# A change to a kernel

A Trainium2 kernel in raw Bass. Each change is traced through the code before it is run; then its result is given, and at the end why.

## The inputs

The reference program's inputs, by name, type and shape:

~~~text
x: float32 [32, 64, 1024]
itok_B_0_15: int32 [32]
L0_cond_weights: float32 [16, 64, 64]
L0_ffn_w_gate: float32 [8, 341, 128]
L0_ffn_w_up: float32 [8, 341, 128]
L0_ffn_w_down: float32 [8, 128, 341]
~~~

## The kernel

This version passes the check below. Parts that the changes do not touch are left out, as marked.

~~~python
import itertools
from contextlib import ExitStack
import concourse.bass as bass
from concourse import mybir
ALU = mybir.AluOpType
ACT = mybir.ActivationFunctionType
F32 = mybir.dt.float32
F16 = mybir.dt.float16
BF16 = mybir.dt.bfloat16
I32 = mybir.dt.int32
AX = mybir.AxisListType
P = 128
TOK = 256
# ... lines 14 to 17 left out
G2 = (-1, 1)
T2 = (-1, 1)
def octonion_signs():
    s = {(0, 0): 1}
    for i in range(1, 8):
        s[0, i] = 1
        s[i, 0] = 1
        s[i, i] = -1
    for a, b, c in TRIPLES:
        for x, y in ((a, b), (b, c), (c, a)):
            s[x, y] = 1
            s[y, x] = -1
    return [[s[i ^ k, i] for i in range(8)] for k in range(8)]
RHO = (1, 1, 1, 1, 1, 1, 1, -1)
# ... lines 32 to 37 left out
def plan():
    e = octonion_signs()
    part, q, pr, r = {}, {}, {}, {}
    for K in range(4):
# ... lines 42 to 65 left out
    for K in range(4):
        for h in range(2):
            total = {}
            def add(w, f, i):
                for j, s in w:
                    total[j, i] = total.get((j, i), 0) + s * f
# ... lines 72 to 83 left out
            assert {x: v for x, v in total.items() if v} == {(i ^ k, i): e[k][i] for i in range(8)}
    return q, pr, r
def down_plan():
    e = octonion_signs()
    corr = {}
    for h in range(2):
        for v in range(2):
            for K in range(4):
                for p in range(4):
                    j = K ^ p
                    given = RHO[K + 4 * h] * KAPPA[p + 4 * v] * F_SIGN[h, v][j] * sum(
                        parity(K & r) * parity(j & r) * parity(p & r) for r in range(4)) // 4
                    if given != e[K + 4 * h][p + 4 * v]:
                        assert (h, v, p) not in corr
                        corr[h, v, p] = (K, weight((j + 4 * (h ^ v), 8 * e[K + 4 * h][p + 4 * v])))
            assert sorted(corr[h, v, p][0] for p in range(4)) == [0, 1, 2, 3]
    return corr
def build(nc, x, cond, cond_w, w_gate, w_up, w_down, out, count):
    NB, C, D = x.shape
    NQ = w_gate.shape[1]
    NT = NB * C // TOK
    BPT = TOK // C
    assert D == 8 * P and 2 * C == P and w_gate.shape == w_up.shape == w_down.shape == (P, NQ, 8, P)
# ... lines 107 to 126 stand in the diff
    Y_PIECES = [slice(0, 4), slice(4, 8), slice(8, 14)]
    NY = len(Y_PIECES)
    wq, wpr, wr = plan()
    corr = down_plan()
# ... lines 131 to 133 left out
    order += [both(j, -1, -1) for j in range(1, 4)] + [both(j, -1, 1) for j in range(1, 4)]
    order += [weight((1, 1), (4, 1)), weight((6, 1), (7, 1)), weight((1, -1), (4, 1)), weight((6, 1), (7, -1))]
    order += [weight((4, 1)), weight((7, 1)), weight((4, -1))]
# ... lines 137 to 142 stand in the diff
    with ExitStack() as ctx:
        def sb(name, shape, dt):
# ... lines 145 to 151 stand in the diff
        y_f = sb("y_f", [P, NOP, TOK], F32)
        y_sq = sb("y_sq", [P, 8, TOK], BF16)
        h_op = sb("h_op", [P, NC, 2, 2, TOK], F16)
        z_op = sb("z_op", [P, NR, 2, 4, TOK], F16)
        h_f = sb("h_f", [P, NC, 2, TOK], F32)
        h_pairs = sb("h_pairs", [P, 2, 2, TOK], F32)
        z_f = sb("z_f", [P, 4, TOK], F32)
        x_in = sb("x_in", [P, SUB, D], F32)
        o_sb = sb("o_sb", [P, SUB, D], F32)
        cond_bd = sb("cond_bd", [P, SUB, P], F32)
        q_sb = sb("q_sb", [P, 2, TOK], F32)
        pu_sb = sb("pu_sb", [P, 2, 2, TOK], F32)
        p_sb, u_sb = pu_sb[:, 0], pu_sb[:, 1]
        ud_sb = sb("ud_sb", [P, SUB, 2, 2, P], F32)
        wd_sb = sb("wd_sb", [P, SUB, 2, 2, 2, P], F32)
        ident = sb("ident", [P, P], F16)
        ones = sb("ones", [P, P], F32)
        minus_ident = sb("minus_ident", [P, P], F16)
        ones_bf = sb("ones_bf", [P, P], BF16)
        idx_sb = sb("idx_sb", [1, NB], I32)
        small = sb("small", [P, 64], F32)
        ps = ctx.enter_context(nc.psum_tensor("ps", [P, 8, 512], F32))
        h_op_f32 = h_op[:].rearrange("p a b c t -> p (a b c t)").bitcast(F32)
# ... lines 175 to 189 left out
        scale = [col(7), col(8), col(9)]
# ... lines 191 to 209 left out
        def gate_scale(T):
            return of_tile(T, 7)
        def up_scale(T):
            return of_tile(T, 8)
        def down_scale(T):
            return of_tile(T, 9)
        Q_BANK, Y_BANK = 6, 7
        def bank_r(s, m):
            return ps[:, 3 * s + m, :].rearrange("p (h t) -> p h t", h=2)
# ... lines 219 to 224 stand in the diff
        bank_norm = ps[:, Y_BANK, 0:TOK]
        def totals(m):
            return ps[:, Y_BANK, TOK:TOK + 1] if m == 2 else ps[:, 3 + m, 0:NQ]
        bank_mix = ps[:, Y_BANK, :].rearrange("p (r o) -> p r o", r=4)
        def down_banks(s):
            return {"c0": ps[:, 3 * s, :].rearrange("p (k o) -> p k o", k=4),
                    "c1": ps[:, 3 * s + 1, :].rearrange("p (k o) -> p k o", k=4),
                    "u0": ps[:, 3 * s + 2, :].rearrange("p (r h o) -> p r h o", r=2, h=2),
                    "u1": ps[:, Q_BANK + s, :].rearrange("p (r h o) -> p r h o", r=2, h=2)}
        gate_loaded = [sem(f"gate_loaded_{w}") for w in range(NQ)]
        up_loaded = [sem(f"up_loaded_{w}") for w in range(NQ)]
# ... lines 236 to 247 left out
        total_ready = sem("total_ready")
        scale_ready = sem("scale_ready")
        fixed_scales = sem("fixed_scales")
# ... lines 251 to 256 stand in the diff
        y_done = sem("y_done")
        y_copied = sem("y_copied")
        y_squared = sem("y_squared")
# ... lines 260 to 265 left out
        q_copied = sem("q_copied")
        pr_done = sem("pr_done")
        gate_done = sem("gate_done")
        up_done = sem("up_done")
        p_ready = sem("p_ready")
        g_ready = sem("g_ready")
        u_ready = sem("u_ready")
        silu_ready = sem("silu_ready")
        h_ready = sem("h_ready")
# ... lines 275 to 280 stand in the diff
        z_ready_dve = sem("z_ready_dve")
        z_hi_ready = sem("z_hi_ready")
        z_lo_ready = sem("z_lo_ready")
# ... lines 284 to 288 left out
        w_added = sem("w_added")
        o_mixed = sem("o_mixed")
        o_ready = sem("o_ready")
# ... lines 292 to 300 stand in the diff
                    (slice(a, a + 1), signs[a]) for a in range(2)]
# ... lines 302 to 309 stand in the diff
            for r in range(4):
                r1, r0 = divmod(r, 2)
                terms = []
                for a in range(2):
                    first = 4 * (h ^ v) + 2 * a
                    sign = f[2 * a] * (1, parity(r1))[a]
                    other = parity(r0) if f[2 * a] == f[2 * a + 1] else -parity(r0)
                    terms += [(first, sign), (first + 1, sign * other)]
                mixes[h, v, r] = sorted(terms, key=lambda t: -t[1])
        MIXES = [(w, h, v) for w in range(NQ) for h, v in F_SIGN]
        assert len(MIXES) == len(MIX_AT)
        def back_to_outputs(eng, s, r0):
            o = o_sb[:, s, :].rearrange("p (h a b o) -> p h a b o", h=2, a=2, b=2)
            for h in range(2):
                for k0 in range(2):
                    signs = [RHO[4 * h + 2 * k1 + k0] * parity(k0 & r0) for k1 in range(2)]
                    k1_runs = [(slice(0, 2), signs[0])] if signs[0] == signs[1] else [
                        (slice(k1, k1 + 1), signs[k1]) for k1 in range(2)]
                    for k1, sign in k1_runs:
                        dst = o[:, h, k1, k0, :]
                        last = eng.tensor_tensor(dst, dst, wd_sb[:, s, k1, r0, h, :],
                                                 ALU.add if sign > 0 else ALU.subtract)
# ... lines 332 to 346 left out
        def _(sp):
# ... lines 348 to 355 left out
            def rows(T, s):
                return slice(T * TOK + s * P, T * TOK + (s + 1) * P)
            def load_residual(T, s):
                if T > 0:
                    sp.wait_ge(out_stored[s], 16 * T)
                sp.dma_start(o_sb[:, s, :], xr[rows(T, s), :]).then_inc(residual_loaded[s], 16)
            def store(T, s):
                sp.wait_ge(o_ready, SUB * T + s + 1)
                sp.dma_start(outr[rows(T, s), :], o_sb[:, s, :]).then_inc(out_stored[s], 16)
# ... lines 365 to 376 left out
            sp.wait_ge(down_c_ready, len(corr))
# ... lines 378 to 388 left out
            for h in range(2):
                cols = slice(h * D // 2, (h + 1) * D // 2)
                sp.wait_ge(c_added, SUB * NT + h)
                sp.dma_start(outr[rows(NT - 1, 1), cols], o_sb[:, 1, cols]).then_inc(out_stored[1], 16)
            for s in range(SUB):
                sp.wait_ge(out_stored[s], 16 * (NT + s))
        @block.gpsimd
        def _(pool):
# ... lines 397 to 402 left out
            for dst, value in ((ident, 1.0), (minus_ident, -1.0)):
                pool.affine_select(out=dst[:], in_=dst[:], compare_op=ALU.not_equal, fill=value, base=0,
                                   pattern=[[-1, P]], channel_multiplier=1).then_inc(ident_set, 1)
            def signed_add(dst, a, b, sign):
                return pool.tensor_tensor(dst, a, b, ALU.add if sign > 0 else ALU.subtract)
            def sum_y(T):
# ... lines 409 to 411 left out
                for lo, hi in ((0, 1), (1, 2), (2, 4)):
                    signed_add(y_f[:, 8 + lo:8 + hi], y_f[:, lo:hi], y_f[:, 4 + lo:4 + hi], TAU[lo]
                               ).then_inc(y_summed, 1)
                pool.wait_ge(y_summed, 5 * T + 3)
                for b in range(2):
                    signed_add(y_f[:, 12 + b], y_f[:, 8 + 2 * b], y_f[:, 9 + 2 * b], T2[b]
                               ).then_inc(y_summed, 1)
            assert TAU[2] == TAU[3]
# ... lines 420 to 425 stand in the diff
                pool.wait_ge(pairs_ready, n + 1)
                if k > 0:
# ... lines 428 to 435 stand in the diff
                if T > 0:
                    for s in range(SUB):
                        back(pool, T - 1, s)
                if T == 0:
                    pool.wait_ge(slots_built[1], NQ * NBUILD)
# ... lines 441 to 447 left out
                if T + 1 < NT:
                    sum_y(T + 1)
                for k in range(2, NR - 1):
                    round_of_z(T, k)
            back(pool, NT - 1, 0)
        @block.scalar
        def _(act):
            def copy_y(T, r):
# ... lines 456 to 458 left out
                act.activation(y_f[:, 2 * r:2 * r + 2, :], bank_y(T, r), ACT.Copy).then_inc(y_copied, 1)
# ... lines 460 to 462 left out
            def y_hi(T):
                act.wait_ge(scales_set, NS * T + 5)
                if T > 0:
                    act.wait_ge(pr_done, NC * T)
                    act.wait_ge(up_done, NC * T)
                for i, ops in enumerate(Y_PIECES):
                    if i == NY - 1:
                        act.wait_ge(y_summed, 5 * T + 5)
                    act.activation(y_op[:, ops, 0, :], y_f[:, ops], ACT.Copy, scale=y_up(T)
                                   ).then_inc(y_hi_ready, 1)
            def split_h(T, c):
                n, s = NC * T + c, c % 2
                act.wait_ge(h_ready, n + 1)
                if T > 0 and c == 0:
                    act.wait_ge(down_u_done, SUB * T)
# ... lines 478 to 489 stand in the diff
                else:
                    act.wait_ge(z_ready, (NR - 1) * T + k + 1)
                if T == 0 and k % 2 == 0:
                    for m in range(2):
# ... lines 494 to 500 stand in the diff
                if (c, half) in Y_AT_FIRST:
# ... lines 502 to 518 stand in the diff
                n = SUB * T + s
                act.wait_ge(down_u_done, n + 1)
                act.wait_ge(scales_set, NS * (T + 1))
                if T > 0:
                    act.wait_ge(wd_ready, n - 1)
                act.activation(ud_sb[:, s], down_banks(s)["u1"], ACT.Copy, scale=down_scale(T)).then_inc(ud_ready, 1)
            def mix_out(i):
                w, h, v = MIXES[i]
                act.wait_ge(down_mixed, i + 1)
                act.activation(down_u[:, w, v, :, h, :], bank_mix, ACT.Copy).then_inc(down_u_ready, 1)
            def sum_abs(n, src, size, dst):
                if n > 0:
                    act.wait_ge(abs_summed, n)
                act.activation(junk[:, 0:size], src, ACT.Abs, accum_out=dst).then_inc(abs_summed, 1)
            def sum_abs_of(m, w):
                act.wait_ge((gate_loaded, up_loaded)[m][w], 16)
                sum_abs(NQ * m + w, raw[m][w].rearrange("p j o -> p (j o)"), raw_n, abs_sum[m][:, w:w + 1])
            for w in range(NQ):
# ... lines 537 to 542 left out
            act.activation(warm, ones[:, 0:1], ACT.Silu)
            for w in range(NQ):
# ... lines 545 to 547 left out
            for w in range(NQ - 1):
# ... lines 549 to 551 left out
            sum_abs(2 * NQ - 1, raw_down_at, NQ * raw_n, abs_sum[2])
            corr_list = list(corr.items())
            per_chunk = -(-len(corr_list) // len(CORR_AFTER))
            for T in range(NT):
                for c in range(NC):
                    chunk(T, c)
                    if T == 0 and c in CORR_AFTER:
                        act.wait_ge(tern_ready[2], NQ)
                        i = per_chunk * CORR_AFTER.index(c)
                        for (h, v, p), (_, ((j, eight),)) in corr_list[i:i + per_chunk]:
                            act.activation(down_c[:, :, v, p, h, :], tern_down[:, :, j, :], ACT.Copy,
# ... lines 563 to 568 stand in the diff
                split_h(T, NC - 1)
                if T + 1 < NT:
                    y_hi(T + 1)
                for k in range(len(Z_LO_AFTER), NR):
# ... lines 573 to 576 left out
        def _(dve):
            def signed_add(dst, a, b, sign):
                return dve.tensor_tensor(dst, a, b, ALU.add if sign > 0 else ALU.subtract)
            def scales(m):
                dve.wait_ge(totals_ready, m + 1)
                src = totals(m)
                if m < 2:
                    dve.tensor_reduce(total[m], src, AX.X, ALU.add).then_inc(total_ready, 1)
                    dve.wait_ge(total_ready, m + 1)
                    src = total[m]
                for dst, f in ((scale[m], 1.0), (half[m], 0.5), (minus_half[m], -0.5)):
                    dve.tensor_scalar(dst, src, f / count, None, ALU.mult).then_inc(scale_ready, 1)
            def scales_of_ffn():
                dve.wait_ge(scale_ready, 6)
                dve.tensor_scalar(bound_scale, scale[0], scale[1], float(D), ALU.mult, ALU.mult).then_inc(
                    fixed_scales, 1)
                dve.tensor_scalar(up_top, scale[1], TOP_H, None, ALU.mult).then_inc(fixed_scales, 1)
            def scale_of_down():
                dve.wait_ge(scale_ready, 9)
                dve.tensor_scalar(down_top, scale[2], 0.25 / TOP_H, None, ALU.mult).then_inc(fixed_scales, 1)
            def ternary(m, w, dst, src, n):
                dve.wait_ge(scale_ready, 3 * (m + 1))
                dve.tensor_scalar(dst, src, minus_half[m], None, ALU.is_lt).then_inc(compared, 1)
                dve.wait_ge(compared, n + 1)
                dve.scalar_tensor_tensor(out=dst, in0=src, scalar=half[m], in1=dst, op0=ALU.is_gt,
# ... lines 602 to 619 stand in the diff
                scale_down(T)
            def y_scales(T):
                n = NS * T
# ... lines 623 to 628 left out
                dve.tensor_scalar(y_down(T), y_pow(T), SQRT_SHIFT / TOP_Y, 2.0 ** -64, ALU.mult, ALU.max
# ... lines 630 to 632 left out
                dve.tensor_scalar(gate_scale(T), y_down(T), scale[0], None, ALU.mult).then_inc(scales_set, 1)
            def h_scales(T):
                n = NS * T
                dve.wait_ge(fixed_scales, 2)
                dve.tensor_scalar(h_bound(T), y_norm2(T), bound_scale, 2.0 ** -100, ALU.mult, ALU.max
# ... lines 638 to 644 left out
                dve.tensor_scalar(up_scale(T), y_down(T), up_top, h_up(T), ALU.mult, ALU.mult
                                  ).then_inc(scales_set, 1)
            def scale_down(T):
                dve.wait_ge(fixed_scales, 3)
                dve.tensor_scalar(down_scale(T), h_pow(T), down_top, None, ALU.mult).then_inc(scales_set, 1)
            def y_lo(T, pieces=range(NY)):
                dve.wait_ge(scales_set, NS * T + 5)
                for i in pieces:
                    ops = Y_PIECES[i]
                    dve.wait_ge(y_hi_ready, NY * T + i + 1)
                    dve.scalar_tensor_tensor(out=y_op[:, ops, 1, :], in0=y_f[:, ops], scalar=y_up(T),
                                             in1=y_op[:, ops, 0, :], op0=ALU.mult, op1=ALU.subtract
                                             ).then_inc(y_ready, 1)
            def h_lo(T, c):
# ... lines 659 to 669 stand in the diff
                pair_up(signed_add, NR - 1, pu_sb).then_inc(pairs_ready_dve, 1)
                dve.wait_ge(pairs_ready_dve, T + 1)
                signed_add(z_dve[:, 0:2], pu_sb[:, 0], pu_sb[:, 1], 1)
                signed_add(z_dve[:, 2:4], pu_sb[:, 0], pu_sb[:, 1], -1).then_inc(z_ready_dve, 1)
            def add_p(dst, bank, m, K):
                pm = p_sb[:, m:m + 1, :]
                if GAM[K] > 0:
# ... lines 677 to 693 stand in the diff
                add_p(bank_r(s, 0), bank_r(s, 0), 0, K).then_inc(g_ready, 1)
                dve.wait_ge(up_done, n + 1)
                if n > 0:
                    dve.wait_ge(h_ready, n)
                add_p(u_sb[:], bank_r(s, 1), 1, K).then_inc(u_ready, 1)
                if c == 0:
                    dve.wait_ge(scales_set, NS * T + 9)
                dve.wait_ge(silu_ready, n + 1)
                dve.wait_ge(u_ready, n + 1)
                dve.scalar_tensor_tensor(out=bank_r(s, 0), in0=u_sb[:], scalar=up_scale(T), in1=bank_r(s, 0),
                                         op0=ALU.mult, op1=ALU.mult).then_inc(h_ready, 1)
            def add_down(T, s, halves=(0, 1)):
# ... lines 706 to 708 left out
                dve.wait_ge(down_c_done, n + 1 + (halves[0] if T == NT - 1 else 0))
                o = o_sb[:, s, :].rearrange("p (h k o) -> p h k o", h=2, k=4)
                for h in halves:
                    last = dve.scalar_tensor_tensor(out=o[:, h], in0=down_banks(s)[f"c{h}"], scalar=down_scale(T),
                                                    in1=o[:, h], op0=ALU.mult, op1=ALU.add)
                last.then_inc(c_added, 1)
            def mix_down(T, s):
# ... lines 716 to 720 left out
                for k1 in range(2):
                    last = dve.scalar_tensor_tensor(out=wd_sb[:, s, k1], in0=down_banks(s)["u0"],
                                                    scalar=down_scale(T), in1=ud_sb[:, s], op0=ALU.mult,
                                                    op1=ALU.subtract if k1 else ALU.add)
                last.then_inc(wd_ready, 1)
# ... lines 726 to 732 left out
            dve.wait_ge(up_loaded[NQ - 1], 16)
# ... lines 734 to 743 left out
            for T in range(NT):
                for c in range(NC):
# ... lines 746 to 750 left out
                    if T == 0:
# ... lines 752 to 754 left out
                            build_table(*TABLE_AFTER[c])
                        if c in DOWN_AFTER:
                            w = DOWN_AFTER[c]
                            ternary(2, w, tern_down[:, w], raw_down[w], next(n_tern))
                    if T == 0 and c == SCALES_AFTER_FIRST:
                        scales_of_tile(1)
# ... lines 761 to 767 stand in the diff
                for k in range(len(Z_LO_AFTER), NR):
                    z_lo(T, k)
                if T + 1 < NT:
                    y_lo(T + 1)
                if T + 1 < NT:
# ... lines 773 to 776 left out
            T = NT - 1
# ... lines 778 to 780 left out
            dve.wait_ge(residual_loaded[1], 16 * NT)
            dve.wait_ge(wd_ready, SUB * NT)
# ... lines 783 to 789 left out
        def _(pe):
            def sum_abs(m):
                pe.wait_ge(abs_summed, (NQ, 2 * NQ - 1, 2 * NQ)[m])
# ... lines 793 to 795 left out
            def mix(i):
# ... lines 797 to 803 left out
                for r in range(4):
                    for t, (j, sign) in enumerate(mixes[h, v, r]):
                        mm = pe.matmul(bank_mix[:, r, :], (ident if sign > 0 else minus_ident)[:], tern_down[:, w, j, :],
                                       start=(r == 0 and t == 0), stop=(t == 3), skip_group_check=True)
                mm.then_inc(down_mixed, 1)
            def y_round(T, r):
# ... lines 810 to 822 left out
                for i in range(2):
                    for s in range(SUB):
                        f = P * (2 * r + i)
                        mm = pe.matmul(bank_y(T, r)[:, i, P * s:P * s + P], x_in[:, s, f:f + P], cond_bd[:, s, :],
                                       start=True, stop=True)
                mm.then_inc(y_done, 1)
            def row_norms(T):
                pe.wait_ge(y_squared, 4 * T + 4)
# ... lines 831 to 840 stand in the diff
                K, q = CHUNKS[c]
                u = NU * T + c // 2
                if u > 0:
# ... lines 844 to 851 stand in the diff
                n, s = NC * T + c, c % 2
                if n >= 2:
# ... lines 854 to 865 stand in the diff
                    if n >= 2:
                        if m == 0:
                            pe.wait_ge(h_lo_ready, n - 1)
                            pe.wait_ge(h_copied, n - 1)
                        else:
                            pe.wait_ge(u_ready, n - 1)
# ... lines 872 to 879 stand in the diff
                    pe.wait_ge(y_ready, NY * T + 2)
                    own(T, c)
                    pe.wait_ge(y_ready, NY * T + 3)
# ... lines 883 to 896 left out
            def first_tile_at(c, half):
                if (c, half) in MIX_AT:
                    mix(MIX_AT.index((c, half)))
# ... lines 900 to 902 left out
                    row_norms(1)
            def down_c_of(w, halves=(0, 1)):
                for p in range(4):
# ... lines 906 to 917 stand in the diff
                begun = set() if first else set(names)
                ends = {bank: i for i, (bank, *_) in enumerate(products)}
                for i, (bank, place, operand, weights) in enumerate(products):
                    mm = pe.matmul(banks[bank][:, place], operand[:, P * s:P * s + P], weights,
                                   start=(bank not in begun), stop=(last and i == ends[bank]), skip_group_check=True)
                    begun.add(bank)
# ... lines 924 to 929 stand in the diff
                pe.wait_ge(p_ready, done - 1 + s)
            def last_down(T):
                n = NR * T
                down_banks_free(T, 0)
                pe.wait_ge(q_copied, NU * (T + 1))
                for w in range(2):
                    down_part(0, down_c_of(w), w == 0, False)
                    pe.wait_ge(z_lo_ready, n + 2 * w + 2)
# ... lines 938 to 942 left out
                pe.wait_ge(z_lo_ready, n + NR)
                down_part(0, down_u_of(2), False, True).then_inc(down_u_done, 1)
                down_part(1, down_u_of(2), False, True).then_inc(down_u_done, 1)
                for h in range(2):
                    for w in range(NQ):
                        mm = down_part(1, down_c_of(w, (h,)), w == 0, w == NQ - 1, (f"c{h}",))
                    mm.then_inc(down_c_done, 1)
            def down(T):
                n = SUB * T
                done = NC * (T + 1)
                if T == 0:
                    pe.wait_ge(down_c_ready, len(corr))
                    pe.wait_ge(down_u_ready, len(MIXES))
                for s in range(SUB):
                    down_banks_free(T, s)
                    if s == 0:
                        pe.wait_ge(q_copied, NU * (T + 1))
                    else:
                        pe.wait_ge(scales_set, NS * (T + 1) + 1)
                    for w in range(2):
                        down_part(s, down_c_of(w), w == 0, False)
                        pe.wait_ge(z_lo_ready, NR * T + 2 * w + 2)
                        down_part(s, down_u_of(w), w == 0, False)
                pe.wait_ge(h_lo_ready, done)
                for s in range(SUB):
                    down_part(s, down_c_of(2), False, True).then_inc(down_c_done, 1)
                pe.wait_ge(z_lo_ready, NR * (T + 1))
# ... lines 970 to 979 left out
            for T in range(NT):
                for c in range(NC):
# ... lines 982 to 986 left out
                    if 0 < T < NT - 1:
                        if c in Y_AFTER:
# ... lines 989 to 994 stand in the diff
                    last_down(T)
_INS = ["x", "itok_B_0_15", "L0_cond_weights", "L0_ffn_w_gate", "L0_ffn_w_up", "L0_ffn_w_down"]
def kernel(**inputs):
# ... lines 998 to 1001 left out
    def in_windows(a, axis):
        n = a.shape[axis]
# ... lines 1004 to 1010 stand in the diff
        inputs[name] = in_windows(_np.asarray(inputs[name]), 1).transpose(3, 1, 0, 2)
    inputs["L0_ffn_w_down"] = in_windows(_np.asarray(inputs["L0_ffn_w_down"]), 2).transpose(3, 2, 0, 1)
    nc = _bacc.Bacc("TRN2", target_bir_lowering=False, num_devices=1)
    arrays, args = {}, []
    for name in _INS:
        a = _np.ascontiguousarray(inputs[name])
        arrays[f"in_{name}_dram"] = a
        args.append(nc.dram_tensor(f"in_{name}_dram", a.shape, _mybir.dt.from_np(a.dtype), kind="ExternalInput").ap())
    args.append(nc.dram_tensor("out_dram", inputs["x"].shape, F32, kind="ExternalOutput").ap())
    build(nc, *args, count)
    r = _run(nc, [arrays], core_ids=[0])
    return r.results[0]["out_dram"]
~~~

## The check

Each version is built for the chip and then run in the instruction-level simulator with its race detector on. The run must end, and the outputs must be finite and agree with the reference within bounds. A version can fail by a data race, a semaphore race, a deadlock, NaN or inf, wrong values, a read of memory that it has not written, or a refusal by the build. The simulator fills memory that was never written with NaN and refuses most reads of bytes that still belong to an earlier tile.

## Change 1, to the kernel above

~~~diff
--- before.py
+++ after.py
@@ -107,20 +107,24 @@
     CHUNKS = [(K, w) for w in range(NQ) for K in range(4)]
     NC = len(CHUNKS)
     NU = NC // 2
+    MID, HALF, REST = 1, P // 2, P // 4
+    assert NQ == 3 and count // (8 * P) - 2 * P <= HALF + REST
+    ROWS = [P, HALF + REST, P]
     NR = 2 * NQ
     NOP = 14
     TOP_Y = float(2 ** 14)
     TOP_H = float(2 ** 14)
     SQRT_SHIFT = float(2 ** 64)
-    Y_AFTER = {1: 0, 2: 1, 4: 2, 5: 3}
-    NORM_AFTER = 7
+    Y_AFTER = {0: 0, 1: 1, 2: 2, 3: 3}
+    NORM_AFTER = 5
+    SCALES_AFTER = 8
     Y_AT_FIRST = {(1, 1): 0, (2, 1): 1, (3, 0): 2, (3, 1): 3}
     NORM_AT_FIRST = (4, 1)
     TERN_AFTER = {1: (1, 1), 3: (0, 2), 5: (1, 2)}
     TABLE_AFTER = {0: (0, 1), 2: (1, 1), 4: (0, 2), 6: (1, 2)}
     DOWN_AFTER = {0: 0, 6: 1, 7: 2}
     SCALES_AFTER_FIRST = 4
-    Z_LO_AFTER = {6: 0, 7: 1, 10: 2, 11: 3}
+    Z_LO_AFTER = {7: 0, 8: 1, 10: 2, 11: 3}
     Z_LO_AFTER_FIRST = {8: 0, 9: 1, 10: 2, 11: 3}
     CORR_AFTER = (8, 9, 10, 11)
     MIX_AT = [(c, half) for c in range(6, 12) for half in range(2)]
@@ -137,6 +141,11 @@
     slots = {w: n for n, w in enumerate(order)}
     assert set(slots) == {w[0] for w in [*wr.values(), *wpr.values()]} | set(wq.values())
     NSLOT = len(slots)
+    e_sign = octonion_signs()
+    KINDS = [[(1, 1), (1, -1), (-1, 1)], [(1, 1), (-1, -1), (-1, 1)]]
+    def direct_place(K, i):
+        j = K ^ i
+        return KINDS[j // 4].index((e_sign[K][i], e_sign[K + 4][i])), j
     NBUILD = 8
     xr = x.rearrange("b c t -> (b c) t")
     outr = out.rearrange("b c t -> (b c) t")
@@ -145,7 +154,9 @@
             return ctx.enter_context(nc.sbuf_tensor(name, shape, dt))
         def sem(name):
             return ctx.enter_context(nc.semaphore(name))
-        table = [sb("gate_table", [P, NSLOT, NQ, P], F16), sb("up_table", [P, NSLOT, NQ, P], F16)]
+        table = [sb("gate_table", [P, NSLOT, NQ - 1, P], F16), sb("up_table", [P, NSLOT, NQ - 1, P], F16)]
+        mid_table = sb("mid_table", [P, NSLOT, 2, HALF], F16)
+        direct = sb("direct", [P, 3, 8, 2, 2, REST], F16)
         down_u = sb("down_u", [P, NQ, 2, 4, 2, P], F16)
         down_c = sb("down_c", [P, NQ, 2, 4, 2, P], F16)
         y_op = sb("y_op", [P, NOP, 2, TOK], F16)
@@ -219,6 +230,12 @@
         def bank_pr(s):
             return ps[:, 3 * s + 2, :].rearrange("p (m t) -> p m t", m=2)
         bank_q = ps[:, Q_BANK, :].rearrange("p (m t) -> p m t", m=2)
+        def bank_mid(K):
+            return ps[:, (0, 3, 1, 4)[K], :].rearrange("p (h t) -> p h t", h=2)
+        def bank_mid_pr(K):
+            return ps[:, 3 * (K % 2) + 2, :].rearrange("p (i t) -> p i t", i=2)[:, K // 2]
+        def bank_rest(i):
+            return ps[:, 3 * i, :].rearrange("p (k t) -> p k t", k=2)
         def bank_y(T, r):
             n = [Y_BANK, 0, 1, 2][r] if T == 0 else Y_BANK
             return ps[:, n, :].rearrange("p (i t) -> p i t", i=2)
@@ -251,6 +268,7 @@
         compared = sem("compared")
         tern_ready = [sem("gate_tern_ready"), sem("up_tern_ready"), sem("down_tern_ready")]
         slots_built = [sem("gate_slots_built"), sem("up_slots_built")]
+        direct_built = sem("direct_built")
         down_mixed = sem("down_mixed")
         down_c_ready = sem("down_c_ready")
         down_u_ready = sem("down_u_ready")
@@ -275,6 +293,12 @@
         h_hi_ready = sem("h_hi_ready")
         h_copied = sem("h_copied")
         h_lo_ready = sem("h_lo_ready")
+        rest_done = sem("rest_done")
+        rest_silu_ready = sem("rest_silu_ready")
+        rest_h_ready = sem("rest_h_ready")
+        rest_hi_ready = sem("rest_hi_ready")
+        rest_copied = sem("rest_copied")
+        rest_lo_ready = sem("rest_lo_ready")
         pairs_ready = sem("pairs_ready")
         z_ready = sem("z_ready")
         pairs_ready_dve = sem("pairs_ready_dve")
@@ -292,9 +316,10 @@
         NS = 10
         z_dve = h_f[:, NC - 4:NC, 1, :]
         def z_of(k):
-            return z_dve if k == NR - 1 else z_f[:]
+            return z_dve if k == NR - 1 else z_f[0:ROWS[k // 2]]
         def pair_up(add, k, pairs):
             w, v = divmod(k, 2)
+            n_rows = ROWS[w]
             for r0 in range(2):
                 signs = [KAPPA[2 * a + 1 + 4 * v] * parity(r0) for a in range(2)]
                 a_runs = [(slice(0, 2), signs[0])] if signs[0] == signs[1] else [
@@ -302,8 +327,8 @@
                 for a, sign in a_runs:
                     c = 4 * w + 2 * a.start
                     n = a.stop - a.start
-                    op = add(pairs[:, a, r0, :], h_f[:, c:c + 2 * n - 1:2, v, :],
-                             h_f[:, c + 1:c + 2 * n:2, v, :], sign)
+                    op = add(pairs[0:n_rows, a, r0, :], h_f[0:n_rows, c:c + 2 * n - 1:2, v, :],
+                             h_f[0:n_rows, c + 1:c + 2 * n:2, v, :], sign)
             return op
         mixes = {}
         for (h, v), f in F_SIGN.items():
@@ -420,6 +445,8 @@
             def round_of_z(T, k):
                 n = (NR - 1) * T + k
                 pool.wait_ge(h_copied, NC * T + 4 * (k // 2) + 4)
+                if k // 2 == MID:
+                    pool.wait_ge(rest_copied, 2 * T + 2)
                 if n > 0:
                     pool.wait_ge(z_ready, n)
                 pair_up(signed_add, k, h_pairs).then_inc(pairs_ready, 1)
@@ -428,8 +455,9 @@
                     pool.wait_ge(z_lo_ready, NR * T + k)
                 elif T > 0:
                     pool.wait_ge(z_lo_ready, NR * T)
-                signed_add(z_f[:, 0:2], h_pairs[:, 0], h_pairs[:, 1], 1)
-                signed_add(z_f[:, 2:4], h_pairs[:, 0], h_pairs[:, 1], -1).then_inc(z_ready, 1)
+                z, pairs = z_of(k), h_pairs[0:ROWS[k // 2]]
+                signed_add(z[:, 0:2], pairs[:, 0], pairs[:, 1], 1)
+                signed_add(z[:, 2:4], pairs[:, 0], pairs[:, 1], -1).then_inc(z_ready, 1)
             pool.wait_ge(slots_built[0], NBUILD)
             sum_y(0)
             for T in range(NT):
@@ -478,12 +506,36 @@
                 if T == 0 and c % 4 == 0:
                     act.wait_ge(tern_ready[0], c // 4 + 1)
                     act.wait_ge(tern_ready[1], c // 4 + 1)
-                act.activation(h_op[:, c, :, 0, :], bank_r(s, 0), ACT.Copy).then_inc(h_hi_ready, 1)
+                mid = CHUNKS[c][1] == MID
+                rows = slice(0, HALF) if mid else slice(0, P)
+                bank = (bank_mid(CHUNKS[c][0]) if mid else bank_r(s, 0))[rows]
+                act.activation(h_op[rows, c, :, 0, :], bank, ACT.Copy).then_inc(h_hi_ready, 1)
                 if T > 0 and c % 4 == 0:
                     act.wait_ge(pairs_ready, (NR - 1) * (T - 1) + min(2 * (c // 4) + 2, NR - 1))
                     if c == NC - 4:
                         act.wait_ge(z_lo_ready, NR * T)
-                act.activation(h_f[:, c], bank_r(s, 0), ACT.Copy).then_inc(h_copied, 1)
+                act.activation(h_f[rows, c], bank, ACT.Copy).then_inc(h_copied, 1)
+            def rest_silu(T, i):
+                n = 2 * T + i
+                act.wait_ge(rest_done, n + 1)
+                if i == 0:
+                    act.wait_ge(g_ready, NC * T + 8)
+                else:
+                    act.wait_ge(h_ready, NC * T + 8)
+                act.activation(pu_sb[0:HALF, i], bank_rest(i)[HALF:P], ACT.Copy)
+                gate = bank_rest(i)[0:HALF]
+                act.activation(gate, gate, ACT.Silu, scale=gate_scale(T)[0:HALF]).then_inc(rest_silu_ready, 1)
+            def split_rest(T, i):
+                act.wait_ge(rest_h_ready, 2 * T + i + 1)
+                slots_of_i = slice(4 * MID + 2 * i, 4 * MID + 2 * i + 2)
+                for h in range(2):
+                    last = act.activation(h_op[HALF:HALF + REST, slots_of_i, h, 0, :],
+                                          bank_rest(i)[REST * h:REST * h + REST], ACT.Copy)
+                last.then_inc(rest_hi_ready, 1)
+                for h in range(2):
+                    last = act.activation(h_f[HALF:HALF + REST, slots_of_i, h, :],
+                                          bank_rest(i)[REST * h:REST * h + REST], ACT.Copy)
+                last.then_inc(rest_copied, 1)
             def z_hi(T, k):
                 if k == NR - 1:
                     act.wait_ge(z_ready_dve, T + 1)
@@ -494,7 +546,7 @@
                         act.wait_ge(slots_built[m], NBUILD * min(NQ, k + 2))
                     if k > 0:
                         act.wait_ge(tern_ready[2], NQ)
-                act.activation(z_op[:, k, 0], z_of(k), ACT.Copy).then_inc(z_hi_ready, 1)
+                act.activation(z_op[0:ROWS[k // 2], k, 0], z_of(k), ACT.Copy).then_inc(z_hi_ready, 1)
             def first_tile_at(c, half):
                 if (c, half) in MIX_AT:
                     mix_out(MIX_AT.index((c, half)))
@@ -502,17 +554,29 @@
                     copy_y(1, Y_AT_FIRST[c, half])
             def chunk(T, c):
                 n, u, s = NC * T + c, NU * T + c // 2, c % 2
+                K, w = CHUNKS[c]
                 if s == 0:
                     act.wait_ge(q_done, u + 1)
                     if n > 0:
                         act.wait_ge(p_ready, n)
-                    act.activation(q_sb[:], bank_q, ACT.Copy).then_inc(q_copied, 1)
-                if c > 0:
+                    if w == MID:
+                        act.activation(q_sb[:, K // 2], bank_q[:, K // 2], ACT.Copy).then_inc(q_copied, 1)
+                    else:
+                        act.activation(q_sb[:], bank_q, ACT.Copy).then_inc(q_copied, 1)
+                if c == 4 * (MID + 1):
+                    split_rest(T, 1)
+                elif c > 0:
                     split_h(T, c - 1)
                 if T == 0:
                     first_tile_at(c, 0)
                 act.wait_ge(g_ready, n + 1)
-                act.activation(bank_r(s, 0), bank_r(s, 0), ACT.Silu, scale=gate_scale(T)).then_inc(silu_ready, 1)
+                if w == MID:
+                    act.wait_ge(h_ready, n)
+                    act.activation(u_sb[0:HALF], bank_mid(K)[HALF:P], ACT.Copy).then_inc(u_ready, 1)
+                    gate = bank_mid(K)[0:HALF]
+                    act.activation(gate, gate, ACT.Silu, scale=gate_scale(T)[0:HALF]).then_inc(silu_ready, 1)
+                else:
+                    act.activation(bank_r(s, 0), bank_r(s, 0), ACT.Silu, scale=gate_scale(T)).then_inc(silu_ready, 1)
                 if T == 0:
                     first_tile_at(c, 1)
             def copy_down(T, s):
@@ -563,6 +627,11 @@
                                            scale=float(eight)).then_inc(down_c_ready, 1)
                     if 0 < T < NT - 1 and c in Y_AFTER:
                         copy_y(T + 1, Y_AFTER[c])
+                    if c == 4 * MID + 3:
+                        split_h(T, c)
+                        rest_silu(T, 0)
+                        split_rest(T, 0)
+                        rest_silu(T, 1)
                     z_after = Z_LO_AFTER if T > 0 else Z_LO_AFTER_FIRST
                     if c in z_after:
                         z_hi(T, z_after[c])
@@ -602,18 +671,30 @@
                                          op1=ALU.subtract).then_inc(tern_ready[m], 1)
             def build_table(m, w):
                 t, built = tern[m][w], slots_built[m]
+                rows = slice(0, HALF) if w == MID else slice(0, P)
                 def to(a, n):
-                    return table[m][:, a:a + n, w, :]
+                    return mid_table[:, a:a + n, m, :] if w == MID else table[m][:, a:a + n, w // 2, :]
                 dve.wait_ge(tern_ready[m], w + 1)
-                signed_add(to(0, 4), t[:, 0:4], t[:, 4:8], 1).then_inc(built, 1)
-                signed_add(to(4, 4), t[:, 0:4], t[:, 4:8], -1).then_inc(built, 1)
-                signed_add(to(14, 2), t[:, 4:7:2], t[:, 1:8:6], 1).then_inc(built, 1)
-                signed_add(to(16, 2), t[:, 4:7:2], t[:, 1:8:6], -1).then_inc(built, 1)
-                dve.tensor_scalar(to(18, 2), t[:, 4:8:3], 1.0, None, ALU.mult).then_inc(built, 1)
-                dve.tensor_scalar(to(20, 1), t[:, 4:5], -1.0, None, ALU.mult).then_inc(built, 1)
+                signed_add(to(0, 4), t[:, 0:4, rows], t[:, 4:8, rows], 1).then_inc(built, 1)
+                signed_add(to(4, 4), t[:, 0:4, rows], t[:, 4:8, rows], -1).then_inc(built, 1)
+                signed_add(to(14, 2), t[:, 4:7:2, rows], t[:, 1:8:6, rows], 1).then_inc(built, 1)
+                signed_add(to(16, 2), t[:, 4:7:2, rows], t[:, 1:8:6, rows], -1).then_inc(built, 1)
+                dve.tensor_scalar(to(18, 2), t[:, 4:8:3, rows], 1.0, None, ALU.mult).then_inc(built, 1)
+                dve.tensor_scalar(to(20, 1), t[:, 4:5, rows], -1.0, None, ALU.mult).then_inc(built, 1)
                 dve.wait_ge(built, NBUILD * w + 2)
                 dve.tensor_scalar(to(8, 3), to(1, 3), -1.0, None, ALU.mult).then_inc(built, 1)
                 dve.tensor_scalar(to(11, 3), to(5, 3), -1.0, None, ALU.mult).then_inc(built, 1)
+                if w == MID:
+                    for h in range(2):
+                        for high in range(2):
+                            src = t[:, 4 * (h ^ high):4 * (h ^ high) + 4, HALF:HALF + REST]
+                            signs = [kind[h] for kind in KINDS[high]]
+                            for sign in (1, -1):
+                                kinds = [k for k in range(3) if signs[k] == sign]
+                                step = kinds[-1] - kinds[0] or 1
+                                dst = direct[:, kinds[0]:kinds[-1] + 1:step, 4 * high:4 * high + 4, m, h, :]
+                                dve.tensor_scalar(dst, src.rearrange("p (a j) o -> p a j o", a=1).broadcast_to(
+                                    [P, len(kinds), 4, REST]), float(sign), None, ALU.mult).then_inc(direct_built, 1)
             def scales_of_tile(T):
                 y_scales(T)
                 h_scales(T)
@@ -659,11 +740,28 @@
                 n, s = NC * T + c, c % 2
                 dve.wait_ge(h_hi_ready, n + 1)
                 dve.wait_ge(h_copied, n + 1)
-                dve.tensor_tensor(h_op[:, c, :, 1, :], bank_r(s, 0), h_op[:, c, :, 0, :], ALU.subtract
+                mid = CHUNKS[c][1] == MID
+                rows = slice(0, HALF) if mid else slice(0, P)
+                bank = (bank_mid(CHUNKS[c][0]) if mid else bank_r(s, 0))[rows]
+                dve.tensor_tensor(h_op[rows, c, :, 1, :], bank, h_op[rows, c, :, 0, :], ALU.subtract
                                   ).then_inc(h_lo_ready, 1)
+            def rest_h(T, i):
+                dve.wait_ge(rest_silu_ready, 2 * T + i + 1)
+                gate = bank_rest(i)[0:HALF]
+                dve.scalar_tensor_tensor(out=gate, in0=pu_sb[0:HALF, i], scalar=up_scale(T)[0:HALF], in1=gate,
+                                         op0=ALU.mult, op1=ALU.mult).then_inc(rest_h_ready, 1)
+            def rest_lo(T, i):
+                dve.wait_ge(rest_copied, 2 * T + i + 1)
+                slots_of_i = slice(4 * MID + 2 * i, 4 * MID + 2 * i + 2)
+                for h in range(2):
+                    last = dve.tensor_tensor(h_op[HALF:HALF + REST, slots_of_i, h, 1, :],
+                                             bank_rest(i)[REST * h:REST * h + REST],
+                                             h_op[HALF:HALF + REST, slots_of_i, h, 0, :], ALU.subtract)
+                last.then_inc(rest_lo_ready, 1)
             def z_lo(T, k):
                 dve.wait_ge(z_hi_ready, NR * T + k + 1)
-                dve.tensor_tensor(z_op[:, k, 1], z_of(k), z_op[:, k, 0], ALU.subtract).then_inc(z_lo_ready, 1)
+                dve.tensor_tensor(z_op[0:ROWS[k // 2], k, 1], z_of(k), z_op[0:ROWS[k // 2], k, 0],
+                                  ALU.subtract).then_inc(z_lo_ready, 1)
             def last_round_of_z(T):
                 dve.wait_ge(h_copied, NC * (T + 1))
                 dve.wait_ge(h_ready, NC * (T + 1))
@@ -677,17 +775,44 @@
                     return dve.tensor_tensor(dst, bank, pm.broadcast_to([P, 2, TOK]), ALU.add)
                 signed_add(dst[:, 0], bank[:, 0], p_sb[:, m], 1)
                 return signed_add(dst[:, 1], bank[:, 1], p_sb[:, m], -1)
+            def mid_chunk(T, c):
+                n, u = NC * T + c, NU * T + c // 2
+                K, bank = CHUNKS[c][0], bank_mid(CHUNKS[c][0])
+                dve.wait_ge(q_copied, u + 1)
+                dve.wait_ge(pr_done, n + 1)
+                if K == 0:
+                    dve.wait_ge(u_ready, n)
+                else:
+                    dve.wait_ge(g_ready, n)
+                signed_add(p_sb[:, 0], bank_mid_pr(K), q_sb[:, K // 2], G2[K // 2] if K % 2 else 1).then_inc(p_ready, 1)
+                h_lo(T, c - 1)
+                dve.wait_ge(p_ready, n + 1)
+                dve.wait_ge(gate_done, n + 1)
+                dve.wait_ge(up_done, n + 1)
+                add_p(bank, bank, 0, K).then_inc(g_ready, 1)
+                dve.wait_ge(silu_ready, n + 1)
+                dve.wait_ge(u_ready, n + 1)
+                gate = bank[0:HALF]
+                dve.scalar_tensor_tensor(out=gate, in0=u_sb[0:HALF], scalar=up_scale(T)[0:HALF], in1=gate,
+                                         op0=ALU.mult, op1=ALU.mult).then_inc(h_ready, 1)
             def chunk(T, c):
+                if CHUNKS[c][1] == MID:
+                    mid_chunk(T, c)
+                    return
                 n, u = NC * T + c, NU * T + c // 2
                 K, s = CHUNKS[c][0], c % 2
                 dve.wait_ge(q_copied, u + 1)
                 dve.wait_ge(pr_done, n + 1)
-                if n > 0:
+                if c == 4 * (MID + 1):
+                    dve.wait_ge(rest_h_ready, 2 * (T + 1))
+                elif n > 0:
                     dve.wait_ge(u_ready, n)
                 if T > 0 and c == 0:
                     dve.wait_ge(z_ready_dve, T)
                 signed_add(p_sb, bank_pr(s), q_sb[:], G2[K // 2] if K % 2 else 1).then_inc(p_ready, 1)
-                if c > 0:
+                if c == 4 * (MID + 1):
+                    rest_lo(T, 1)
+                elif c > 0:
                     h_lo(T, c - 1)
                 dve.wait_ge(p_ready, n + 1)
                 dve.wait_ge(gate_done, n + 1)
@@ -761,7 +886,12 @@
                     z_after = Z_LO_AFTER if T > 0 else Z_LO_AFTER_FIRST
                     if c in z_after:
                         z_lo(T, z_after[c])
-                    if T > 0 and T + 1 < NT and c == NORM_AFTER + 1:
+                    if c == 4 * MID + 3:
+                        h_lo(T, c)
+                        rest_h(T, 0)
+                        rest_lo(T, 0)
+                        rest_h(T, 1)
+                    if T > 0 and T + 1 < NT and c == SCALES_AFTER:
                         scales_of_tile(T + 1)
                 h_lo(T, NC - 1)
                 last_round_of_z(T)
@@ -831,10 +961,11 @@
                 for i in range(8):
                     mm = pe.matmul(bank_norm, ones_bf[:], y_sq[:, i, :], start=(i == 0), stop=(i == 7))
                 mm.then_inc(norm_done, 1)
-            def group(dst, m, terms):
-                for i, (slot, q, op) in enumerate(terms):
+            def group(dst, m, q, terms):
+                for i, (slot, op) in enumerate(terms):
+                    weights = mid_table[:, slot] .rearrange("p m o -> p (m o)") if q == MID else table[m][:, slot, q // 2, :]
                     for e in range(2):
-                        mm = pe.matmul(dst, table[m][:, slot, q, :], y_op[:, op, e, :],
+                        mm = pe.matmul(dst, weights, y_op[:, op, e, :],
                                        start=(i == 0 and e == 0), stop=(i == len(terms) - 1 and e == 1))
                 return mm
             def shared_pair(T, c):
@@ -844,8 +975,8 @@
                     pe.wait_ge(q_copied, u)
                 if T > 0 and c == 0:
                     pe.wait_ge(ud_ready, SUB * (T - 1) + 1)
-                for m in range(2):
-                    mm = group(bank_q[:, m], m, [(slots[wq[K // 2, b]], q, 12 + b) for b in range(2)])
+                for m in [K // 2] if q == MID else range(2):
+                    mm = group(bank_q[:, m], m, q, [(slots[wq[K // 2, b]], 12 + b) for b in range(2)])
                 mm.then_inc(q_done, 1)
             def shared(T, c):
                 K, q = CHUNKS[c]
@@ -854,12 +985,46 @@
                     pe.wait_ge(p_ready, n - 1)
                 if T > 0 and c < 2:
                     pe.wait_ge(wd_ready, SUB * (T - 1) + c + 1)
-                for m in range(2):
-                    mm = group(bank_pr(s)[:, m], m, [(slots[wpr[K, b][0]], q, 8 + wpr[K, b][1]) for b in range(2)])
+                terms = [(slots[wpr[K, b][0]], 8 + wpr[K, b][1]) for b in range(2)]
+                if q == MID:
+                    mm = group(bank_mid_pr(K), None, q, terms)
+                else:
+                    for m in range(2):
+                        mm = group(bank_pr(s)[:, m], m, q, terms)
                 mm.then_inc(pr_done, 1)
+            def mid_own(T, c):
+                n, K = NC * T + c, CHUNKS[c][0]
+                if K < 2:
+                    pe.wait_ge(h_lo_ready, n - 1)
+                    pe.wait_ge(h_copied, n - 1)
+                else:
+                    pe.wait_ge(u_ready, n - 3)
+                for h in range(2):
+                    mm = group(bank_mid(K)[:, h], None, MID, [(slots[wr[h, K, p][0]], wr[h, K, p][1]) for p in range(4)])
+                    mm.then_inc(up_done if h else gate_done, 1)
+            def direct_weights(K, i):
+                kind, j = direct_place(K, i)
+                return direct[:, kind, j].rearrange("p m h o -> p (m h o)")
+            def rest(T, i):
+                pe.wait_ge(h_lo_ready, NC * T + 4 * MID + i + 1)
+                pe.wait_ge(h_copied, NC * T + 4 * MID + i + 1)
+                if T == 0:
+                    pe.wait_ge(direct_built, 16)
+                for k in range(2):
+                    for j in range(8):
+                        for e in range(2):
+                            mm = pe.matmul(bank_rest(i)[:, k], direct_weights(2 * i + k, j), y_op[:, j, e, :],
+                                           start=(j == 0 and e == 0), stop=(j == 7 and e == 1))
+                mm.then_inc(rest_done, 1)
             def own(T, c):
                 K, q = CHUNKS[c]
                 n, s = NC * T + c, c % 2
+                if q == MID:
+                    mid_own(T, c)
+                    return
+                if 0 <= c - 4 * (MID + 1) < 2:
+                    pe.wait_ge(rest_lo_ready, 2 * T + c - 4 * (MID + 1) + 1)
+                    pe.wait_ge(rest_copied, 2 * T + c - 4 * (MID + 1) + 1)
                 if T > 0 and c < 2:
                     pe.wait_ge(c_added, SUB * (T - 1) + c + 1)
                 for m in range(2):
@@ -872,8 +1037,8 @@
                     if T == 0 and c % 4 == 0:
                         pe.wait_ge(slots_built[m], NBUILD * (q + 1))
                     for h in range(2):
-                        mm = group(bank_r(s, m)[:, h], m, [(slots[wr[h, K, p][0]], q, wr[h, K, p][1])
-                                                           for p in range(4)])
+                        mm = group(bank_r(s, m)[:, h], m, q, [(slots[wr[h, K, p][0]], wr[h, K, p][1])
+                                                              for p in range(4)])
                     mm.then_inc(up_done if m else gate_done, 1)
             def gate_up(T, c):
                 if c == 0:
@@ -906,12 +1071,13 @@
                     for v in range(2):
                         for e in range(2):
                             for h in halves:
-                                yield (f"c{h}", corr[h, v, p][0], h_op[:, 4 * w + p, v, e], down_c[:, w, v, p, h])
+                                yield (f"c{h}", corr[h, v, p][0], h_op[0:ROWS[w], 4 * w + p, v, e],
+                                       down_c[0:ROWS[w], w, v, p, h])
             def down_u_of(w):
                 for v in range(2):
                     for e in range(2):
                         for r in range(4):
-                            yield f"u{r // 2}", r % 2, z_op[:, 2 * w + v, e, r], down_u[:, w, v, r]
+                            yield f"u{r // 2}", r % 2, z_op[0:ROWS[w], 2 * w + v, e, r], down_u[0:ROWS[w], w, v, r]
             def down_part(s, products, first, last, names=("c0", "c1", "u0", "u1")):
                 banks = down_banks(s)
                 products = list(products)
@@ -924,6 +1090,7 @@
                 return mm
             def down_banks_free(T, s):
                 done = NC * (T + 1)
+                pe.wait_ge(rest_lo_ready, 2 * (T + 1))
                 pe.wait_ge(h_lo_ready, done - 1 + s)
                 pe.wait_ge(h_copied, done - 1 + s)
                 pe.wait_ge(u_ready, done - 1 + s)
@@ -989,6 +1156,9 @@
                             y_round(T + 1, Y_AFTER[c])
                         if c == NORM_AFTER:
                             row_norms(T + 1)
+                    if c == 4 * MID + 3:
+                        for i in range(2):
+                            rest(T, i)
                 if T + 1 < NT:
                     down(T)
                 else:
@@ -1004,7 +1174,7 @@
         pad = [(0, 0)] * 3
         pad[axis] = (0, -n % P)
         a = _np.pad(a, pad)
-        return a.reshape(*a.shape[:axis], -1, P, *a.shape[axis + 1:])
+        return a.reshape(*a.shape[:axis], -1, P, *a.shape[axis + 1:]).take([0, 2, 1], axis)
     count = inputs["L0_ffn_w_gate"].size
     inputs = dict(inputs)
     for name in ("L0_ffn_w_gate", "L0_ffn_w_up"):
~~~

### Trace

1. The diff, hunk by hunk.
 - Constants: `MID=1`, `HALF=64`, `REST=32`, `ROWS=[128, 96, 128]`. `Y_AFTER` and `NORM_AFTER` move; `SCALES_AFTER` is new. `Z_LO_AFTER` becomes `{7: 0, 8: 1, 10: 2, 11: 3}`; `Z_LO_AFTER_FIRST` is untouched.
 - `KINDS`, `direct_place`; the tables lose one window; `mid_table` and `direct` are new in SBUF.
 - `bank_mid` (banks 0, 3, 1, 4), `bank_mid_pr` (halves of 2 and 5), `bank_rest` (0, 3).
 - Semaphores `direct_built` and six `rest_*`.
 - `z_of`, `pair_up`, `round_of_z`: rows cut by `ROWS`; a new pool wait on `rest_copied`.
 - ACT: `split_h` by rows, new `rest_silu` and `split_rest`, `z_hi` rows, `chunk` for MID, four calls after chunk 7.
 - DVE: `build_table`, `h_lo`, `rest_h`, `rest_lo`, `z_lo` rows, `mid_chunk`, `chunk`, four calls after chunk 7, and `SCALES_AFTER`.
 - PE: `group`, `shared_pair`, `shared`, `mid_own`, `rest`, `own`, the down products, a wait in `down_banks_free`, and `rest` after chunk 7.
 - Host: `.take([0, 2, 1], axis)` makes the padded window number 1.

2. Space. `to(20, 1)` ends at slot 21. The tables shrink by 2 x 21 x 128 x 2 = 10752 bytes per partition. `mid_table` adds 21 x 2 x 64 x 2 = 5376 and `direct` adds 3 x 8 x 2 x 2 x 32 x 2 = 6144. Growth is 768 bytes. The printed allocations come to about 194 KiB, against roughly 208 KiB usable by the Trainium skill's SBUF page. It fits.

3. `direct` writes. For `high=0, h=0` the signs are [1, 1, -1], giving kinds [0, 1] and [2]. For `high=0, h=1` they are [1, -1, 1], giving [0, 2] with step 2 and [1]. `high=1` gives [0], [1, 2], then [0, 2], [1]. That is 8 increments per `m` and 16 in total, which matches `pe.wait_ge(direct_built, 16)`. The source index `4 * (h ^ high) + low` equals `j ^ 4h`, as needed for component `K + 4h`. Whether `KINDS[..].index` finds every sign pair rests on `TRIPLES`, which is left out.

4. Does `mid_own` lack the `slots_built` wait that `own` has? It does. At T=0, c=4 it waits for `h_lo_ready >= 3`. `h_lo(T, 2)` is called inside DVE chunk 3, behind `build_table(1, 1)` attached to c=2. The Trainium skill's TensorE page calls the Vector queue strict FIFO, so a third `h_lo` comes after the tables. `shared` could come before `own` only under the left-out lines of `gate_up`, which cannot be judged here.

5. Banks. At c=4, bank 0 was last used by chunk 2, and `h_lo_ready`/`h_copied` at n-1=3 cover it. At c=5, bank 3 is covered by 4. At c=6, bank 1 needs chunk 2's up read: `u_ready >= 3`. At c=7, bank 4 needs `u_ready >= 4`. `rest(0)` waits for `h_lo_ready >= 12T+5`, which covers chunk 4's bank 0; `rest(1)` waits for 12T+6, which covers chunk 5's bank 3. `own(8)` and `own(9)` wait for `rest_lo_ready` and `rest_copied` before reusing banks 0 and 3; banks 1 and 4 come after `h_lo_ready` 7 and 8. These orders close.

6. `u_ready` now has two incrementers, ACT in MID chunks and DVE elsewhere. Can they overlap? At c=4 ACT first waits `h_ready >= n`, which follows DVE's increment for chunk 3. At c=8 DVE has already waited `u_ready >= n+1` in `mid_chunk` 7. The increments are ordered.

7. `pu_sb` reuse. `rest_silu(0)` writes the `p_sb` half after `g_ready >= 12T+8`, and `rest_silu(1)` the `u_sb` half after `h_ready >= 12T+8`. DVE chunk 8 rewrites `p_sb` after `rest_h_ready >= 2(T+1)`. Closed.

8. Now the order of the calls after chunk 7 on both engines, first at T=0. ACT runs `split_h(0, 7)`, `rest_silu(0, 0)`, `split_rest(0, 0)`, `rest_silu(0, 1)`. DVE runs `h_lo(0, 7)`, `rest_h(0, 0)`, `rest_lo(0, 0)`, `rest_h(0, 1)`. `Z_LO_AFTER_FIRST` has no key 7, so no `z` call falls between. `split_rest(0, 0)` needs `rest_h_ready >= 1`, which DVE supplies once `rest_silu_ready` is 1; `rest_lo(0, 0)` then needs `rest_copied >= 1`. Every value is supplied and the first tile passes chunk 7.

9. The same place at T=1, where `z_after` is `Z_LO_AFTER` and key 7 maps to k=0. ACT's program text is:
 `if c == 4 * MID + 3:` with `split_h`, `rest_silu(T, 0)`, `split_rest(T, 0)`, `rest_silu(T, 1)`, followed by `if c in z_after: z_hi(T, z_after[c])`.
 DVE's text is the other way round: `if c in z_after: z_lo(T, z_after[c])`, and only then `if c == 4 * MID + 3:` with `h_lo`, `rest_h(T, 0)`, `rest_lo(T, 0)`, `rest_h(T, 1)`.
 Does DVE's `z_lo(1, 0)` wait on something behind ACT's rest work? It waits `dve.wait_ge(z_hi_ready, NR * T + k + 1)` = 6 + 0 + 1 = 7. Tile 0 gave exactly 6 increments, k = 0..5, so the seventh is `z_hi(1, 0)`, the sole incrementer being `z_hi`. On ACT that instruction sits behind `split_rest(1, 0)`, which waits `rest_h_ready >= 2*1 + 0 + 1 = 3`. Tile 0 gave 2. The third comes from DVE's `rest_h(1, 0)`, which sits behind `z_lo(1, 0)`.

10. Can either wait be passed early? `rest_h_ready` is incremented only in `rest_h`, on DVE; `z_hi_ready` only in `z_hi`, on ACT. Each engine works through its own stream in order, and a wait holds what follows it. So DVE holds at `z_hi_ready >= 7` with the value 6, while ACT holds at `rest_h_ready >= 3` with the value 2 (if not earlier, since `split_h` and `rest_silu` need only DVE chunk 7 and PE `rest_done`). PE then stalls at `own(1, 8)` on `rest_lo_ready >= 3`. The cycle closes regardless of timing.

11. Does T=1 exist? `first_tile_at` calls `row_norms(1)` and `copy_y(1, ...)`, and DVE calls `scales_of_tile(1)` without a test on `NT`, so at least two tiles are built. The keys 6 and 7 of the old `Z_LO_AFTER` had no rest work between them, so the old order was free of this cycle.

12. Weighing. The layout, counts and bank waits traced above hold through the first tile. The cycle between `z_lo(1, 0)` and `split_rest(1, 0)` is certain on every schedule of the second tile. The unread parts (`TRIPLES`, `gate_up`) give no printed fault. The forecast is a hang in tile 1 after chunk 7.

Verdict before the run: it deadlocks (chance of passing: 3 in 100).

### Result

The version deadlocked.

~~~text
DeadlockException: Deadlock detected!
simulate(): machine quiescent with 12 timeline(s) still parked — deadlock:
  Core 0: ACT waits for DVE, DVE waits for ACT.
  Core 0: ACT is stuck at I-1583 (Activation, kernel.py:532): rest_h_ready (Sem156) is 2 and must be >= 3. DVE I-3113 (TensorScalarPtr, kernel.py:751) would add 1, but comes 3 instructions after I-3108, where DVE is stuck; 13 more instructions would add to it.
  Core 0: DVE is stuck at I-3108 (TensorTensor, kernel.py:763): z_hi_ready (Sem164) is 6 and must be >= 7. ACT I-1592 (Activation, kernel.py:549) would add 1, but comes 7 instructions after I-1583, where ACT is stuck; 41 more instructions would add to it.
  Core 0: PE is stuck at I-6421 (EventSemaphore, just before kernel.py:968): rest_lo_ready (Sem159) is 2 and must be >= 3. DVE I-3116 (TensorTensor, kernel.py:757) would add 1, but co
~~~

## Trying a fix

Step 9 found this: DVE's `z_lo(1, 0)` holds at `z_hi_ready` 6 of 7, ACT's `split_rest(1, 0)` at `rest_h_ready` 2 of 3. PE's `rest_lo_ready`, 2 of 3, is downstream; its line is cut. DVE must run its rest calls before `z_lo`, matching ACT's order.

~~~diff
--- before.py
+++ after.py
@@ -885,6 +885,4 @@
                         scales_of_tile(1)
                     z_after = Z_LO_AFTER if T > 0 else Z_LO_AFTER_FIRST
-                    if c in z_after:
-                        z_lo(T, z_after[c])
                     if c == 4 * MID + 3:
                         h_lo(T, c)
@@ -892,4 +890,6 @@
                         rest_lo(T, 0)
                         rest_h(T, 1)
+                    if c in z_after:
+                        z_lo(T, z_after[c])
                     if T > 0 and T + 1 < NT and c == SCALES_AFTER:
                         scales_of_tile(T + 1)
~~~

`rest_h(1, 0)` now precedes `z_lo(1, 0)`, so `split_rest(1, 0)` and `rest_silu(1, 1)` can finish and ACT reaches `z_hi(1, 0)`. `rest_h(1, 1)` also precedes it, so chunk 8's `split_rest(1, 1)` is supplied. The pool's round 1 still gets `z_lo_ready` 7 before DVE chunk 8. No count or space changes, and the first tile keeps its order. A race or wrong value later in tile 1, hidden until now, is the remaining risk. Chance of passing: 85 in 100.

The patched version passed the check.

The patched version passed, so tiles from the second on get past chunk 7 and no later race or wrong value shows in the simulator; it was not run on a chip. The patch cures the fault by matching ACT's order and adds no wait. It gives up only issuing `z_lo(T, 0)` ahead of DVE's rest calls, a place where it could not have completed. The "must" before the patch is too strong: by the printed waits, moving ACT's `z_hi` ahead of its four rest calls would break the cycle too. No other printed place needs mending.

## Why change 1 failed

The deciding rule comes from the code: each engine's stream runs in order, and `z_hi_ready` and `rest_h_ready` each have one incrementing engine, so the two engines deadlock when each has its wait on the other's semaphore ahead of the increment that the other waits for. Here ACT waits for `rest_h_ready` ahead of `z_hi`, and DVE waits for `z_hi_ready` ahead of `rest_h`. Before the change no rest work stood beside the `z_after` lines. The Trainium skill's page on hangs names unsatisfiable semaphore waits as a cause, so a chip would hang too (not run).

The trace in hindsight. Steps 8 to 10 decided it: they set the two call orders side by side at key 7 and reached the values that the run printed, PE's wait included.

Step 2 is false in "about 194 KiB". The printed allocations total 209664 bytes per partition plus `idx_sb`, about 204.75 KiB, which leaves 3328 bytes less `idx_sb` under 208 KiB. The conclusion that it fits stands, and the program did build and run. The 768 bytes of growth recounts correctly.

The result bears out step 11: T=1 exists. Steps 3 and 4 rested partly on left-out lines, `TRIPLES` and `gate_up`; the pass of the patched version speaks for both.

To carry over. When a change inserts cross-engine handshakes beside existing ones in two engines' streams, write out each engine's call order for every trip where both fall on the same index, including trips steered by a different dictionary such as `Z_LO_AFTER`, and check that no two engines each wait ahead of the increment that the other needs. Orders that differ are harmless where the waits do not close such a cycle.
